# A change to a kernel

A Trainium2 kernel in raw Bass. Each change is traced through the code before it is run; then its result is given, and at the end why.

## The inputs

From the reference program:

~~~python
kernel_name = 'mk_seq_preln_d1_jaxref_r8_d6c5cf'
~~~

The reference program's inputs, by name, type and shape:

~~~text
L0_attn_x: float32 [16, 256, 128]
L0_attn_w_qkv: float32 [384, 128]
L0_attn_b_qkv: float32 [384]
L0_attn_w_proj: float32 [128, 128]
L0_attn_b_proj: float32 [128]
L0_ffn_Wqkv: float32 [6, 128, 3072]
L0_ffn_q_scale: float32 [6, 64]
L0_ffn_k_scale: float32 [6, 64]
L0_ffn_Wo: float32 [6, 1024, 128]
L0_ffn_ln_g: float32 [6, 128]
L0_ffn_ln_b: float32 [6, 128]
L0_ffn_W1: float32 [6, 128, 682]
L0_ffn_b1: float32 [6, 682]
L0_ffn_W2: float32 [6, 341, 128]
L0_ffn_b2: float32 [6, 128]
~~~

## The kernel

This version passes the check below. Parts that the changes do not touch are left out, as marked.

~~~python
from contextlib import ExitStack
import numpy as np
import concourse.bass as bass
from concourse import mybir
ALU = mybir.AluOpType
ACT = mybir.ActivationFunctionType
F32 = mybir.dt.float32
BF16 = mybir.dt.bfloat16
I32 = mybir.dt.int32
AX_X = mybir.AxisListType.X
P = 128
SEQS, N_TOK, DIM = 16, 256, 128
TOKENS = SEQS * N_TOK
DEPTH = 6
HEADS, DIM_HEAD = 16, 64
INNER = HEADS * DIM_HEAD
DIM_INNER = int(DIM * 4 * 2 / 3)
HEAD_DIM0 = DIM // HEADS
SCALE0 = HEAD_DIM0 ** -0.5
QK_SCALE = 8.0
WINDOW = 32
BLOCK_Q = 64
BLOCK_K = BLOCK_Q + WINDOW
BLOCKS = N_TOK // BLOCK_Q
PADDED = N_TOK + WINDOW
QUADS = 8
UNIT = 512
UNITS = TOKENS // UNIT
LN_EPS = 1e-5
RSQRT_MAGIC = 1597463007.0
NEWTON_OPS = 11
FIRST_N = 2
F_CHUNKS = [(c * P, min(P, DIM_INNER - c * P)) for c in range(-(-DIM_INNER // P))]
NF = len(F_CHUNKS)
DEEP_STEPS = [
    ([("PJ", 0)], [("PJ", 1)], []),
    ([("PJ", 2)], [("PJ", 3)], []),
    ([("PJ", 4)], [], [("V", 0)]),
    ([("PJ", 5)], [("V", 1)], [("V", 2)]),
    ([("PJ", 6)], [("TK", 0)], [("V", 3)]),
    ([("PJ", 7)], [("TQ", 0), ("TK", 1)], [("V", 4)]),
    ([("TQ", 1)], [("TK", 2), ("TQ", 2)], [("V", 5)]),
    ([("TK", 3)], [("V", 6), ("TQ", 3)], [("V", 7)]),
]
FIRST_STEPS = [
    ([("Q", 0)], [], []), ([("K", 0)], [], []), ([], [], [("V0", 0)]), ([], [], [("V0", 1)]),
    ([], [], [("V0", 2)]), ([], [], [("V0", 3)]), ([], [], []), ([], [], []),
]
STEPS = QUADS
EXP_LAG, PT_LAG, PV_LAG = 1, 2, 3
PROJECT_STEP = 3
INPUT_STEP = 4
DRAIN = PROJECT_STEP + 1
class Geometry:
    def __init__(self, first):
        self.first = first
        self.steps = FIRST_STEPS if first else DEEP_STEPS
        order = [item for step in self.steps for place in step for item in place]
        assert len(order) % 3 == 0
        self.order = order
        self.index = {item: j for j, item in enumerate(order)}
        self.act_index = {item: j for j, item in enumerate(i for i in order if i[0] != "V0")}
        self.dve_index = {item: j for j, item in enumerate(i for i in order if i[0] not in ("V", "Q", "K"))}
        self.acts, self.dves = len(self.act_index), len(self.dve_index)
        self.items = len(order)
        self.quads_per_out = 4 if first else 2
        self.outs = QUADS // self.quads_per_out
        self.chunks = 1 if first else INNER // P
        self.lead = WINDOW // 2 if first else WINDOW
class Buffers:
    pass
def counts(e, n, pers):
    if isinstance(n, int):
        c = {per: n * per for per in pers}
    else:
        c = {per: (e.snap(n * per) if per > 1 else n) for per in pers}
    return c, {per: v - per for per, v in c.items()}, {per: v + per for per, v in c.items()}
def bf16_parts_matmul(e, out, stat, moving, start, stop, skip=False):
    (sh, sl), (mh, ml) = stat, moving
    e.matmul(out, sh, mh, start=start, stop=False, skip_group_check=skip)
    e.matmul(out, sh, ml, start=False, stop=False, skip_group_check=skip)
    return e.matmul(out, sl, mh, start=False, stop=stop, skip_group_check=skip)
def rsqrt_op(e, i, x, y, a, src, floor, scale):
    if i == 0:
        return e.tensor_scalar(x, src, floor, scale, ALU.max, ALU.mult)
    if i == 1:
        return e.tensor_scalar(y.bitcast(I32), x.bitcast(I32), -0.5, RSQRT_MAGIC, ALU.mult, ALU.add)
    if i % 3 == 2:
        return e.tensor_tensor(a, y, y, ALU.mult)
    if i % 3 == 0:
        return e.scalar_tensor_tensor(a, a, -0.5, x, ALU.mult, ALU.mult)
    return e.scalar_tensor_tensor(y, a, 1.5, y, ALU.add, ALU.mult)
def quad_heads(g, m):
    t, quad = divmod(m, 4)
    if g.first:
        return t, 32 * quad, 32, [(r, 4 * quad + r) for r in range(4)]
    half, odd = divmod(quad, 2)
    return t, 64 * odd, 64, [(4 * half + j, 8 * half + 2 * j + odd) for j in range(4)]
class AttentionSems:
    def __init__(self, ctx, nc, tag):
        def sem(name):
            return ctx.enter_context(nc.semaphore(f"{tag}_{name}"))
        self.x_hi = sem("x_hi")
        self.x_lo = sem("x_lo")
        self.work_full = sem("work_full")
        self.work_read = sem("work_read")
        self.work_free = sem("work_free")
        self.rotated = sem("rotated")
        self.newton = sem("newton")
        self.k_scaled = sem("k_scaled")
        self.scores = sem("scores")
        self.row_max = sem("row_max")
        self.neg_max = sem("neg_max")
        self.exps = sem("exps")
        self.recip = sem("recip")
        self.probs = sem("probs")
        self.pt_full = sem("pt_full")
        self.pt_copied = sem("pt_copied")
        self.pv_full = sem("pv_full")
        self.out_hi = sem("out_hi")
        self.out_lo = sem("out_lo")
        self.proj_full = sem("proj_full")
        self.residual = sem("residual")
def pe_credit(e, g, s):
    e.sem_inc(s.work_full, FIRST_N * g.items)
    e.sem_inc(s.scores, FIRST_N * 8)
    e.sem_inc(s.pt_full, FIRST_N * 8)
    e.sem_inc(s.pv_full, FIRST_N * 8)
    e.sem_inc(s.proj_full, FIRST_N)
def act_credit(e, g, s):
    e.sem_inc(s.x_hi, FIRST_N * 2)
    e.sem_inc(s.work_read, FIRST_N * g.acts)
    e.sem_inc(s.exps, FIRST_N * 8)
    e.sem_inc(s.pt_copied, FIRST_N * 8)
    e.sem_inc(s.out_hi, FIRST_N * g.outs)
def dve_credit(e, g, s):
    e.sem_inc(s.x_lo, FIRST_N * 2)
    e.sem_inc(s.work_free, FIRST_N * g.dves)
    e.sem_inc(s.newton, FIRST_N * 2 * NEWTON_OPS)
    e.sem_inc(s.row_max, FIRST_N * 8)
    e.sem_inc(s.neg_max, FIRST_N * 8)
    e.sem_inc(s.recip, FIRST_N * 8)
    e.sem_inc(s.out_lo, FIRST_N * g.outs)
    e.sem_inc(s.residual, FIRST_N)
def pool_credit(e, g, s):
    e.sem_inc(s.rotated, FIRST_N * 8)
    e.sem_inc(s.k_scaled, FIRST_N * 4)
    e.sem_inc(s.probs, FIRST_N * 8)
def pe_item(e, g, s, b, item, c, nxt):
    kind, u = item
    j = g.index[item]
    bank = b.work[j % 3]
    before = g.order[j - 3]
    if before in g.dve_index:
        e.wait_ge(s.work_free, c[g.dves] + g.dve_index[before] + 1 - (g.dves if j < 3 else 0))
    else:
        e.wait_ge(s.work_read, c[g.acts] + g.act_index[before] + 1 - (g.acts if j < 3 else 0))
    if kind == "PJ":
        isq, t, half = u // 4, (u % 4) // 2, u % 2
        col = (0 if isq else INNER) + 512 * half
        tok = slice(g.lead + P * t, g.lead + P * (t + 1))
        for k, (xp, wp) in enumerate([(b.xh, b.wh), (b.xh, b.wl), (b.xl, b.wh)]):
            mm = e.matmul(bank[:, :], xp[:, nxt, tok], wp[:, col:col + 512], start=(k == 0), stop=(k == 2))
    elif kind == "V":
        blk, half = divmod(u, 2)
        col = 2 * INNER + 512 * half
        tok = slice(BLOCK_Q * blk, BLOCK_Q * blk + BLOCK_K)
        for k, (xp, wp) in enumerate([(b.xh, b.wh), (b.xh, b.wl), (b.xl, b.wh)]):
            mm = e.matmul(bank[0:BLOCK_K, :], xp[:, nxt, tok], wp[:, col:col + 512], start=(k == 0), stop=(k == 2))
    elif kind in ("TQ", "TK"):
        if kind == "TQ":
            e.wait_ge(s.rotated, c[8] + 4 + u + 1)
            src = b.rot[:, 4 + u, :]
        else:
            e.wait_ge(s.k_scaled, c[4] + u + 1)
            src = b.rot[:, u, :]
        for p in range(4):
            mm = e.transpose(bank[:, P * p:P * (p + 1)], src[:, P * p:P * (p + 1)], b.ident[:, :])
    elif kind in ("Q", "K"):
        col = 0 if kind == "Q" else DIM
        tok = slice(g.lead, g.lead + N_TOK)
        mm = e.matmul(bank[:, 0:N_TOK], b.w0[:, col:col + P], b.x0[:, nxt, tok], start=True, stop=True)
    else:
        tok = slice(BLOCK_Q * u, BLOCK_Q * u + BLOCK_K)
        mm = e.matmul(bank[0:BLOCK_K, 0:DIM], b.x0[:, nxt, tok], b.w0[:, 2 * DIM:3 * DIM], start=True, stop=True)
    mm.then_inc(s.work_full, 1)
def pe_scores(e, g, s, b, m, c, par):
    t, row, rows, heads = quad_heads(g, m)
    bank = b.scores[m % 2]
    e.wait_ge(s.exps, c[8] + m - 1)
    if m == 0 and g.first:
        e.wait_ge(s.work_read, c[g.acts] + g.acts)
    elif m == 0:
        e.wait_ge(s.work_free, c[g.dves] + max(g.dve_index[(k, u)] for k in ("TQ", "TK") for u in (0, 1)) + 1)
    elif m == 4 and not g.first:
        e.wait_ge(s.work_free, c[g.dves] + g.dves)
    mask = b.maskb[:, b.mask_of(g, t), :].unsqueeze(1).broadcast_to([P, 4, BLOCK_K])
    e.matmul(bank[:, 0:4 * BLOCK_K].rearrange("p (h k) -> p h k", h=4), b.identb[:, :], mask,
             start=True, stop=False, skip_group_check=True)
    r = slice(row, row + rows)
    for k in range(2):
        blk = 2 * t + k
        for j, (slot, _) in enumerate(heads):
            qs = slice(P * t + BLOCK_Q * k, P * t + BLOCK_Q * (k + 1))
            ks = slice(BLOCK_Q * blk, BLOCK_Q * blk + BLOCK_K)
            out = bank[64 * k:64 * k + 64, BLOCK_K * j:BLOCK_K * (j + 1)]
            stop = k == 1 and j == 3
            if g.first:
                last = e.matmul(out, b.q0[r, par, slot, qs], b.k0[r, par, ks], start=False, stop=stop, skip_group_check=True)
            else:
                last = bf16_parts_matmul(e, out, (b.qh[r, par, slot, qs], b.ql[r, par, slot, qs]),
                                         (b.kh[r, par, slot, ks], b.kl[r, par, slot, ks]), False, stop, skip=True)
    last.then_inc(s.scores, 1)
def pe_transpose_probs(e, g, s, b, m, c):
    e.wait_ge(s.probs, c[8] + m + 1)
    e.wait_ge(s.pt_copied, c[8] + m - 1)
    if m == 2:
        e.wait_ge(s.residual, c[1] + 0)
    for j in range(4):
        mm = e.transpose(b.pt[m % 2][0:BLOCK_K, P * j:P * (j + 1)], b.probs[:, m % 4, j, :], b.ident[:, :])
    mm.then_inc(s.pt_full, 1)
def pe_values(e, g, s, b, m, c, par):
    t, row, rows, heads = quad_heads(g, m)
    e.wait_ge(s.pt_copied, c[8] + m + 1)
    if m == 0:
        if g.first:
            e.wait_ge(s.work_free, c[g.dves] + g.dves)
        else:
            e.wait_ge(s.work_read, c[g.acts] + g.acts)
    if m % g.quads_per_out == 0:
        done = s.out_hi if g.first else s.out_lo
        e.wait_ge(done, c[g.outs] + m // g.quads_per_out)
    for k in range(2):
        blk = 2 * t + k
        for j, (slot, h) in enumerate(heads):
            probs = b.ptf[:, m % 2, P * j + BLOCK_Q * k:P * j + BLOCK_Q * (k + 1)]
            if g.first:
                col = 128 * j + row
                mm = e.matmul(b.out[row:row + 32, BLOCK_Q * k:BLOCK_Q * (k + 1)], b.v[:, par, blk, col:col + 32],
                              probs, start=(j == 0), stop=(j == 3))
            else:
                col = P * (slot % 4) + BLOCK_Q * k
                mm = e.matmul(b.out[row:row + 64, col:col + BLOCK_Q],
                              b.v[:, par, blk, DIM_HEAD * h:DIM_HEAD * (h + 1)], probs, start=True, stop=True)
    mm.then_inc(s.pv_full, 1)
def pe_project(e, g, s, b, c):
    out = b.pt[0][:, 0:N_TOK]
    if g.first:
        e.wait_ge(s.out_hi, c[g.outs] + g.outs)
        mm = e.matmul(out, b.wo0[:, :], b.ot[:, :], start=True, stop=True)
    else:
        e.wait_ge(s.out_lo, c[g.outs] + g.outs)
        for p in range(g.chunks):
            mm = bf16_parts_matmul(e, out, (b.woh[:, p, :], b.wol[:, p, :]), (b.oth[:, p, :], b.otl[:, p, :]),
                                   p == 0, p == g.chunks - 1)
    mm.then_inc(s.proj_full, 1)
def lagging(m, lag, c, cp, par, prev, cur):
    if m >= lag:
        return (m - lag, c, par) if cur else None
    return (m - lag + QUADS, cp, 1 - par) if prev else None
def pe_slot(e, g, s, b, n, par, prev, cur, nxt):
    c, cp, cn = counts(e, n, (g.items, g.acts, g.dves, 8, 4, 2, g.outs, 1))
    for m in range(STEPS if cur else DRAIN):
        places = g.steps[m] if nxt else ([], [], [])
        if nxt and m == 0:
            e.wait_ge(s.x_hi if g.first else s.x_lo, cn[2] + 2)
        for item in places[0]:
            pe_item(e, g, s, b, item, cn, 1 - par)
        if cur:
            pe_scores(e, g, s, b, m, c, par)
        quad = lagging(m, PT_LAG, c, cp, par, prev, cur)
        if quad:
            pe_transpose_probs(e, g, s, b, quad[0], quad[1])
        for item in places[1]:
            pe_item(e, g, s, b, item, cn, 1 - par)
        quad = lagging(m, PV_LAG, c, cp, par, prev, cur)
        if quad:
            pe_values(e, g, s, b, *quad)
        if prev and m == PROJECT_STEP:
            pe_project(e, g, s, b, cp)
        for item in places[2]:
            pe_item(e, g, s, b, item, cn, 1 - par)
def pe_first_items(e, g, s, b, n):
    c, _, _ = counts(e, n, (g.items, g.acts, g.dves, 8, 4, 2))
    e.wait_ge(s.x_hi if g.first else s.x_lo, c[2] + 2)
    for step in g.steps:
        for item in step[0] + step[1] + step[2]:
            pe_item(e, g, s, b, item, c, 0)
def act_input(e, g, s, b, n, seq, par):
    c, _, _ = counts(e, n, (g.items, g.acts, g.dves, 2))
    e.wait_ge(s.work_full, c[g.items] - g.items)
    if g.first:
        e.activation(b.x0[:, par, g.lead:g.lead + N_TOK], b.X[:, bass.ds(seq * N_TOK, N_TOK)], ACT.Copy).then_inc(s.x_hi, 2)
    else:
        e.activation(b.xh[0:64, par, g.lead:PADDED], b.X[0:64, bass.ds(seq * N_TOK, N_TOK)], ACT.Copy).then_inc(s.x_hi, 1)
        e.activation(b.xh[64:P, par, g.lead + 1:PADDED], b.X[64:P, bass.ds(seq * N_TOK, N_TOK - 1)], ACT.Copy).then_inc(s.x_hi, 1)
def dve_input(e, g, s, b, n, seq, par):
    if g.first:
        return
    c, _, _ = counts(e, n, (2,))
    a = g.lead
    for k, (r, d) in enumerate([(slice(0, 64), 0), (slice(64, P), 1)]):
        e.wait_ge(s.x_hi, c[2] + k + 1)
        e.tensor_tensor(b.xl[r, par, a + d:a + N_TOK], b.X[r, bass.ds(seq * N_TOK, N_TOK - d)],
                        b.xh[r, par, a + d:a + N_TOK], ALU.subtract).then_inc(s.x_lo, 1)
def act_item(e, g, s, b, item, c, nxt):
    kind, u = item
    j = g.index[item]
    bank = b.work[j % 3]
    if kind == "V0":
        return
    e.wait_ge(s.work_full, c[g.items] + j + 1)
    if kind == "PJ":
        if u >= 2:
            e.wait_ge(s.work_free, c[g.dves] + g.dve_index[("PJ", u - 2)] + 1)
        e.activation(b.sq[:, u % 2, :], bank[:, :], ACT.Square).then_inc(s.work_read, 1)
    elif kind == "V":
        blk, half = divmod(u, 2)
        e.activation(b.v[:, nxt, blk, 512 * half:512 * (half + 1)], bank[0:BLOCK_K, :], ACT.Copy).then_inc(s.work_read, 1)
    elif kind in ("TQ", "TK"):
        t, half = divmod(u, 2)
        dst, off = (b.qh, 0) if kind == "TQ" else (b.kh, g.lead)
        e.activation(dst[:, nxt, 4 * half:4 * half + 4, off + P * t:off + P * (t + 1)],
                     bank[:, :].rearrange("p (h t) -> p h t", h=4), ACT.Copy).then_inc(s.work_read, 1)
    elif kind == "Q":
        for r in range(4):
            op = e.activation(b.q0[:, nxt, r, :], bank[:, 0:N_TOK], ACT.Identity, bias=b.qbias[:, r:r + 1],
                              scale=b.rowmask[:, r:r + 1])
        op.then_inc(s.work_read, 1)
    else:
        e.activation(b.k0[:, nxt, g.lead:g.lead + N_TOK], bank[:, 0:N_TOK], ACT.Identity, bias=b.qkb[:, 1:2]).then_inc(s.work_read, 1)
def first_values(v, par, blk):
    flat = v[:, par, blk, 0:4 * (DIM + HEAD_DIM0)].rearrange("p (r x) -> p r x", r=4)
    return flat[:, :, 0:128].rearrange("p r (g y) -> p r g y", g=4)[:, :, :, 0:HEAD_DIM0]
def act_exp(e, g, s, b, m, c, par):
    t, row, rows, heads = quad_heads(g, m)
    if m == 0 and not g.first:
        e.wait_ge(s.newton, c[2 * NEWTON_OPS] + 2 * NEWTON_OPS)
    e.wait_ge(s.neg_max, c[8] + m + 1)
    e.wait_ge(s.pt_full, c[8] + m - 3)
    for j, (_, h) in enumerate(heads):
        scale = SCALE0 if g.first else b.rq[:, par, t * HEADS + h:t * HEADS + h + 1]
        op = e.activation(b.probs[:, m % 4, j, :], b.scores[m % 2][:, BLOCK_K * j:BLOCK_K * (j + 1)], ACT.Exp,
                          bias=b.nmax[:, m % 2, j:j + 1], scale=scale, accum_out=b.den[:, m % 4, j:j + 1])
    op.then_inc(s.exps, 1)
def act_copy_pt(e, g, s, b, m, c):
    e.wait_ge(s.pt_full, c[8] + m + 1)
    e.wait_ge(s.pv_full, c[8] + m - 1)
    e.activation(b.ptf[:, m % 2, :], b.pt[m % 2][0:BLOCK_K, :], ACT.Copy).then_inc(s.pt_copied, 1)
def out_views(g, b, i, part):
    t, half = divmod(i, 2)
    return (part[:, 4 * half:4 * half + 4, P * t:P * (t + 1)],
            b.out[:, :].rearrange("p (h t) -> p h t", h=4))
def act_out_hi(e, g, s, b, i, c):
    e.wait_ge(s.pv_full, c[8] + g.quads_per_out * (i + 1))
    if i == 0:
        e.wait_ge(s.proj_full, c[1] + 0)
    if g.first:
        e.activation(b.ot[:, P * i:P * (i + 1)], b.out[:, 0:P], ACT.Copy).then_inc(s.out_hi, 1)
    else:
        dst, src = out_views(g, b, i, b.oth)
        e.activation(dst, src, ACT.Copy).then_inc(s.out_hi, 1)
def out_number(g, quad):
    return quad // g.quads_per_out if (quad + 1) % g.quads_per_out == 0 else None
def act_slot(e, g, s, b, n, seq, par, prev, cur, nxt, with_input):
    c, cp, cn = counts(e, n, (g.items, g.acts, g.dves, 8, 4, 2, g.outs, 1, 2 * NEWTON_OPS))
    for m in range(STEPS if cur else DRAIN):
        places = g.steps[m] if nxt else ([], [], [])
        for item in places[0]:
            act_item(e, g, s, b, item, cn, 1 - par)
        quad = lagging(m, EXP_LAG, c, cp, par, prev, cur)
        if quad:
            act_exp(e, g, s, b, *quad)
        for item in places[1]:
            act_item(e, g, s, b, item, cn, 1 - par)
        quad = lagging(m, PT_LAG, c, cp, par, prev, cur)
        if quad:
            act_copy_pt(e, g, s, b, quad[0], quad[1])
        quad = lagging(m, PV_LAG, c, cp, par, prev, cur)
        if quad and out_number(g, quad[0]) is not None:
            act_out_hi(e, g, s, b, out_number(g, quad[0]), quad[1])
        for item in places[2]:
            act_item(e, g, s, b, item, cn, 1 - par)
        if with_input and m == INPUT_STEP:
            act_input(e, g, s, b, n + 2, seq + 2, par)
def act_first_items(e, g, s, b, n, seq):
    act_input(e, g, s, b, n, seq, 0)
    act_input(e, g, s, b, n + 1, seq + 1, 1)
    c, _, _ = counts(e, n, (g.items, g.acts, g.dves, 4, 1))
    for step in g.steps:
        for item in step[0] + step[1] + step[2]:
            act_item(e, g, s, b, item, c, 0)
def dve_item(e, g, s, b, item, c, nxt):
    kind, u = item
    j = g.index[item]
    bank = b.work[j % 3]
    if item not in g.dve_index:
        return
    if kind == "V0":
        e.wait_ge(s.work_full, c[g.items] + j + 1)
    else:
        e.wait_ge(s.work_read, c[g.acts] + g.act_index[item] + 1)
    if kind == "PJ":
        isq, t, half = u // 4, (u % 4) // 2, u % 2
        col = (0 if isq else 2 * HEADS) + HEADS * t + 8 * half
        e.tensor_reduce(b.ss[:, nxt, col:col + 8], b.sq[:, u % 2, :].rearrange("p (h d) -> p h d", h=8), AX_X, ALU.add)
        pj = bank[:, :].rearrange("p (h s d) -> p h s d", h=8, s=2)
        first = 0 if isq else 2
        cos = b.table[:, t, first, :].rearrange("p (s d) -> p s d", s=2).unsqueeze(1).broadcast_to([P, 8, 2, 32])
        sin = b.table[:, t, first + 1, :].rearrange("p (s d) -> p s d", s=2).unsqueeze(1).broadcast_to([P, 8, 2, 32])
        e.wait_ge(s.rotated, c[8] + u - 1)
        e.tensor_tensor(b.m1[:, u % 2, :].rearrange("p (h s d) -> p h s d", h=8, s=2), pj, cos, ALU.mult)
        e.tensor_tensor(b.m2[:, u % 2, :].rearrange("p (h s d) -> p h s d", h=8, s=2), pj[:, :, ::-1, :], sin,
                        ALU.mult).then_inc(s.work_free, 1)
    elif kind in ("TQ", "TK"):
        t, half = divmod(u, 2)
        hi, lo, off = (b.qh, b.ql, 0) if kind == "TQ" else (b.kh, b.kl, g.lead)
        where = (slice(None), nxt, slice(4 * half, 4 * half + 4), slice(off + P * t, off + P * (t + 1)))
        e.tensor_tensor(lo[where], bank[:, :].rearrange("p (h t) -> p h t", h=4), hi[where],
                        ALU.subtract).then_inc(s.work_free, 1)
    else:
        e.tensor_tensor(first_values(b.v, nxt, u), bank[0:BLOCK_K, 0:DIM].rearrange("p (g r d) -> p r g d", g=4, r=4),
                        b.vbias[:, :].rearrange("p (g r d) -> p r g d", g=4, r=4), ALU.add).then_inc(s.work_free, 1)
def dve_newton(e, g, s, b, i, c, nxt):
    isq, op = divmod(i, NEWTON_OPS)
    cols = slice(0, 2 * HEADS) if isq else slice(2 * HEADS, 4 * HEADS)
    if op == 0:
        last = g.dve_index[("PJ", 7 if isq else 3)]
        e.wait_ge(s.work_free, c[g.dves] + last + 1)
    e.wait_ge(s.newton, c[2 * NEWTON_OPS] + i)
    x, a = b.nx[:, cols], b.na[:, cols]
    y = b.rq[:, nxt, :] if isq else b.rk[:, :]
    scale = 1.0 / (QK_SCALE * QK_SCALE) if isq else 1.0
    rsqrt_op(e, op, x, y, a, b.ss[:, nxt, cols], 1e-24, scale).then_inc(s.newton, 1)
def dve_max(e, g, s, b, m, c, par):
    t, row, rows, heads = quad_heads(g, m)
    e.wait_ge(s.scores, c[8] + m + 1)
    e.tensor_reduce(b.rmax[:, m % 2, :], b.scores[m % 2][:, 0:4 * BLOCK_K].rearrange("p (h k) -> p h k", h=4),
                    AX_X, ALU.max).then_inc(s.row_max, 1)
    e.wait_ge(s.row_max, c[8] + m + 1)
    if g.first:
        e.tensor_scalar(b.nmax[:, m % 2, :], b.rmax[:, m % 2, :], -SCALE0, None, ALU.mult).then_inc(s.neg_max, 1)
    else:
        h0 = t * HEADS + heads[0][1]
        e.scalar_tensor_tensor(b.nmax[:, m % 2, :], b.rmax[:, m % 2, :], -1.0, b.rq[:, par, h0:h0 + 7:2],
                               ALU.mult, ALU.mult).then_inc(s.neg_max, 1)
def dve_recip(e, g, s, b, m, c):
    e.wait_ge(s.exps, c[8] + m + 1)
    e.reciprocal(b.rden[:, m % 4, :], b.den[:, m % 4, :]).then_inc(s.recip, 1)
def dve_out_lo(e, g, s, b, i, c):
    e.wait_ge(s.out_hi, c[g.outs] + i + 1)
    dst, src = out_views(g, b, i, b.otl)
    hi, _ = out_views(g, b, i, b.oth)
    e.tensor_tensor(dst, src, hi, ALU.subtract).then_inc(s.out_lo, 1)
def dve_residual(e, g, s, b, c, seq):
    e.wait_ge(s.proj_full, c[1] + 1)
    if g.first:
        x = b.X1[:, bass.ds(seq * N_TOK, N_TOK)]
        e.scalar_tensor_tensor(x, b.pt[0][:, 0:N_TOK], b.qkb[:, 2:3], x, ALU.add, ALU.add).then_inc(s.residual, 1)
    else:
        x = b.X[:, bass.ds(seq * N_TOK, N_TOK)]
        e.tensor_tensor(x, b.pt[0][:, 0:N_TOK], x, ALU.add).then_inc(s.residual, 1)
NEWTON_AT = {2: range(0, 5), 3: range(5, 11), 6: range(11, 17), 7: range(17, 22)}
def dve_slot(e, g, s, b, n, seq, par, prev, cur, nxt, with_input):
    c, cp, cn = counts(e, n, (g.items, g.acts, g.dves, 8, 4, 2, g.outs, 1, 2 * NEWTON_OPS))
    for m in range(STEPS if cur else DRAIN):
        places = g.steps[m] if nxt else ([], [], [])
        newton = list(NEWTON_AT.get(m, ())) if nxt and not g.first else []
        def step_newton():
            if newton:
                dve_newton(e, g, s, b, newton.pop(0), cn, 1 - par)
        if cur:
            dve_max(e, g, s, b, m, c, par)
        step_newton()
        for item in places[0]:
            dve_item(e, g, s, b, item, cn, 1 - par)
        step_newton()
        quad = lagging(m, EXP_LAG, c, cp, par, prev, cur)
        if quad:
            dve_recip(e, g, s, b, quad[0], quad[1])
        step_newton()
        for item in places[1]:
            dve_item(e, g, s, b, item, cn, 1 - par)
        step_newton()
        quad = lagging(m, PV_LAG, c, cp, par, prev, cur)
        if quad and not g.first and out_number(g, quad[0]) is not None:
            dve_out_lo(e, g, s, b, out_number(g, quad[0]), quad[1])
        step_newton()
        for item in places[2]:
            dve_item(e, g, s, b, item, cn, 1 - par)
        if prev and m == PROJECT_STEP:
            dve_residual(e, g, s, b, cp, seq - 1)
        if with_input and m == INPUT_STEP:
            dve_input(e, g, s, b, n + 2, seq + 2, par)
        while newton:
            step_newton()
def dve_first_items(e, g, s, b, n, seq):
    dve_input(e, g, s, b, n, seq, 0)
    dve_input(e, g, s, b, n + 1, seq + 1, 1)
    c, _, _ = counts(e, n, (g.items, g.acts, g.dves, 8, 4, 2 * NEWTON_OPS))
    for m, step in enumerate(g.steps):
        for item in step[0] + step[1] + step[2]:
            dve_item(e, g, s, b, item, c, 0)
        if not g.first:
            for i in NEWTON_AT.get(m, ()):
                dve_newton(e, g, s, b, i, c, 0)
def pool_rotate(e, g, s, b, u, c):
    e.wait_ge(s.work_free, c[g.dves] + g.dve_index[("PJ", u)] + 1)
    e.wait_ge(s.work_full, c[g.items] + g.index[("TQ", u - 4) if u >= 4 else ("TK", u)] + 1 - g.items)
    e.tensor_tensor(b.rot[:, u, :], b.m1[:, u % 2, :], b.m2[:, u % 2, :], ALU.add).then_inc(s.rotated, 1)
def pool_scale_k(e, g, s, b, u, c):
    if u == 0:
        e.wait_ge(s.newton, c[2 * NEWTON_OPS] + NEWTON_OPS)
        e.wait_ge(s.rotated, c[8] + 4)
    t, half = divmod(u, 2)
    rk = b.rk[:, t * HEADS + 8 * half:t * HEADS + 8 * half + 8].unsqueeze(2).broadcast_to([P, 8, DIM_HEAD])
    v = b.rot[:, u, :].rearrange("p (h d) -> p h d", h=8)
    e.tensor_tensor(v, v, rk, ALU.mult).then_inc(s.k_scaled, 1)
def pool_normalise(e, g, s, b, m, c):
    e.wait_ge(s.recip, c[8] + m + 1)
    p = b.probs[:, m % 4, :, :]
    e.tensor_tensor(p, p, b.rden[:, m % 4, :].unsqueeze(2).broadcast_to([P, 4, BLOCK_K]), ALU.mult).then_inc(s.probs, 1)
SCALE_K_AT = {3: (0, 1), 4: (2,), 5: (3,)}
def pool_items(e, g, s, b, m, c):
    if g.first:
        return
    for u in SCALE_K_AT.get(m, ()):
        pool_scale_k(e, g, s, b, u, c)
    for kind, u in g.steps[m][0] + g.steps[m][1] + g.steps[m][2]:
        if kind == "PJ":
            pool_rotate(e, g, s, b, u, c)
def pool_slot(e, g, s, b, n, prev, cur, nxt):
    c, cp, cn = counts(e, n, (g.items, g.acts, g.dves, 8, 4, 2 * NEWTON_OPS))
    for m in range(STEPS if cur else DRAIN):
        quad = lagging(m, EXP_LAG, c, cp, 0, prev, cur)
        if quad:
            pool_normalise(e, g, s, b, quad[0], quad[1])
        if nxt:
            pool_items(e, g, s, b, m, cn)
def pool_first_items(e, g, s, b, n):
    c, _, _ = counts(e, n, (g.items, g.acts, g.dves, 8, 4, 2 * NEWTON_OPS))
    for m in range(STEPS):
        pool_items(e, g, s, b, m, c)
def sequences(e, first_n, slot):
    slot(first_n, 0, 0, False, True, True, True)
    with e.Fori(0, (SEQS - 4) // 2) as i:
        for k in range(2):
            seq = e.snap(i * 2 + k + 1)
            slot(e.snap(first_n + seq), seq, 1 - k, True, True, True, True)
    for seq in range(SEQS - 3, SEQS + 1):
        slot(first_n + seq, seq, seq % 2, True, seq < SEQS, seq < SEQS - 1, seq < SEQS - 2)
def pe_attention(e, g, s, b, n):
    pe_first_items(e, g, s, b, n)
    sequences(e, n, lambda n, seq, par, prev, cur, nxt, inp: pe_slot(e, g, s, b, n, par, prev, cur, nxt))
def act_attention(e, g, s, b, n):
    act_first_items(e, g, s, b, n, 0)
    sequences(e, n, lambda n, seq, par, prev, cur, nxt, inp: act_slot(e, g, s, b, n, seq, par, prev, cur, nxt, inp))
def dve_attention(e, g, s, b, n):
    dve_first_items(e, g, s, b, n, 0)
    sequences(e, n, lambda n, seq, par, prev, cur, nxt, inp: dve_slot(e, g, s, b, n, seq, par, prev, cur, nxt, inp))
def pool_attention(e, g, s, b, n):
    pool_first_items(e, g, s, b, n)
    sequences(e, n, lambda n, seq, par, prev, cur, nxt, inp: pool_slot(e, g, s, b, n, prev, cur, nxt))
class FfnSems:
    def __init__(self, ctx, nc, tag):
        def sem(name):
            return ctx.enter_context(nc.semaphore(f"{tag}_{name}"))
        self.shifted = sem("shifted")
        self.mean = sem("mean")
        self.centred = sem("centred")
        self.squares = sem("squares")
        self.variance = sem("variance")
        self.newton = sem("newton")
        self.diag = sem("diag")
        self.rstd = sem("rstd")
        self.normed = sem("normed")
        self.affine = sem("affine")
        self.up_full = sem("up_full")
        self.gelu = sem("gelu")
        self.gated = sem("gated")
        self.down_full = sem("down_full")
        self.residual = sem("residual")
def pe_ffn_credit(e, s):
    e.sem_inc(s.mean, UNITS)
    e.sem_inc(s.variance, UNITS)
    e.sem_inc(s.rstd, UNITS)
    e.sem_inc(s.up_full, NF * UNITS)
    e.sem_inc(s.down_full, UNITS)
def act_ffn_credit(e, s):
    e.sem_inc(s.shifted, UNITS)
    e.sem_inc(s.affine, UNITS)
    e.sem_inc(s.gelu, NF * UNITS)
def dve_ffn_credit(e, s):
    e.sem_inc(s.centred, UNITS)
    e.sem_inc(s.newton, NEWTON_OPS + 1)
    e.sem_inc(s.diag, UNITS)
    e.sem_inc(s.normed, UNITS)
    e.sem_inc(s.gated, NF * UNITS)
    e.sem_inc(s.residual, UNITS)
def pool_ffn_credit(e, s):
    e.sem_inc(s.squares, UNITS)
def unit(a, u):
    return a[:, bass.ds(u * UNIT, UNIT)]
def norm_source(b, plain, u):
    return unit(b.X1, u) if plain else b.xs[:, u % 2, :]
def stats_act(e, s, b, layer):
    base = layer * UNITS + UNITS
    for u in range(UNITS):
        e.wait_ge(s.centred, base + u - 1)
        e.activation(b.xs[0:64, u % 2, :], b.X[0:64, u * UNIT:(u + 1) * UNIT], ACT.Copy)
        dst = b.xs[64:P, u % 2, :].rearrange("p (q t) -> p q t", t=N_TOK)
        src = b.X[64:P, u * UNIT:(u + 1) * UNIT].rearrange("p (q t) -> p q t", t=N_TOK)
        e.activation(dst[:, :, 1:N_TOK], src[:, :, 0:N_TOK - 1], ACT.Copy).then_inc(s.shifted, 1)
def stats_pe(e, s, b, base, plain):
    for u in range(UNITS + 1):
        if u < UNITS:
            if not plain:
                e.wait_ge(s.shifted, base + u + 1)
            e.wait_ge(s.centred, base + u - 1)
            e.matmul(b.bank[u % 2][:, :], b.inv_dim[:, :], norm_source(b, plain, u), start=True, stop=True).then_inc(s.mean, 1)
        if u >= 1:
            e.wait_ge(s.squares, base + u)
            for t in range(4):
                v = 4 * (u - 1) + t
                mm = e.matmul(b.bank[2][:, v:v + 1], b.sqc[:, (u - 1) % 2, P * t:P * (t + 1)], b.inv_dim[:, 0:1],
                              start=True, stop=True)
            mm.then_inc(s.variance, 1)
def stats_dve(e, s, b, base, plain):
    for u in range(UNITS):
        e.wait_ge(s.mean, base + u + 1)
        if u == 0:
            e.wait_ge(s.normed, base + 0)
        e.tensor_tensor(unit(b.xc, u), norm_source(b, plain, u), b.bank[u % 2][:, :], ALU.subtract).then_inc(s.centred, 1)
def stats_pool(e, s, b, base):
    for u in range(UNITS):
        e.wait_ge(s.centred, base + u + 1)
        e.wait_ge(s.variance, base + u - 1)
        e.tensor_tensor(b.sqc[:, u % 2, :], unit(b.xc, u), unit(b.xc, u), ALU.mult).then_inc(s.squares, 1)
def rstd_dve(e, s, b, base, base_newton):
    e.wait_ge(s.variance, base + UNITS)
    e.tensor_scalar(b.var[:, :], b.bank[2][:, 0:4 * UNITS], LN_EPS, None, ALU.add).then_inc(s.newton, 1)
    for i in range(NEWTON_OPS):
        e.wait_ge(s.newton, base_newton + i + 1)
        rsqrt_op(e, i, b.nx[:, 0:32], b.rstd[:, :], b.na[:, 0:32], b.var[:, :], 0.0, 1.0).then_inc(s.newton, 1)
def norm_dve_diag(e, s, b, base, base_newton, u, par):
    e.wait_ge(s.newton, base_newton + NEWTON_OPS + 1)
    e.wait_ge(s.rstd, base - 1)
    e.tensor_tensor(b.diag[:, par, :, :], b.ident[:, :].unsqueeze(1).broadcast_to([P, 4, P]),
                    b.rstd[:, bass.ds(u * 4, 4)].unsqueeze(2).broadcast_to([P, 4, P]), ALU.mult).then_inc(s.diag, 1)
def norm_pe(e, s, b, base, par):
    e.wait_ge(s.diag, base + 1)
    e.wait_ge(s.normed, base - 1)
    e.matmul(b.bank[7 * par][:, :], b.ones[:, :], b.diag[:, par, :, :].rearrange("p a b -> p (a b)"), start=True, stop=True).then_inc(s.rstd, 1)
def norm_dve(e, s, b, base, u, par, dst):
    e.wait_ge(s.rstd, base + 1)
    e.tensor_tensor(unit(dst, u), unit(b.xc, u), b.bank[7 * par][:, :], ALU.mult).then_inc(s.normed, 1)
def affine_act(e, s, b, base, base3, u, par):
    e.wait_ge(s.normed, base + 1)
    e.wait_ge(s.up_full, base3 - NF)
    e.activation(b.xn[:, par, :], unit(b.xc, u), ACT.Identity, bias=b.vec[:, 1:2], scale=b.vec[:, 0:1]).then_inc(s.affine, 1)
def up_pe(e, s, b, base, base3, par):
    e.wait_ge(s.affine, base + 1)
    for c, (at, size) in enumerate(F_CHUNKS):
        ring = (par + c) % 2
        e.wait_ge(s.gated, base3 + c - 1)
        for k, off in enumerate((DIM_INNER, 0)):
            mm = e.matmul(b.bank[1 + 2 * ring + k][0:size, :], b.w1[:, off + at:off + at + size], b.xn[:, par, :],
                          start=True, stop=True)
        mm.then_inc(s.up_full, 1)
def gelu_act(e, s, b, base3, par):
    for c, (at, size) in enumerate(F_CHUNKS):
        ring = (par + c) % 2
        e.wait_ge(s.up_full, base3 + c + 1)
        e.wait_ge(s.gated, base3 + c - 1)
        e.activation(b.ge[0:size, ring, :], b.bank[1 + 2 * ring][0:size, :], ACT.Gelu,
                     bias=b.vec[0:size, 5 + c:6 + c]).then_inc(s.gelu, 1)
def gate_dve(e, s, b, base, base3, par):
    e.wait_ge(s.down_full, base - 1)
    for c, (at, size) in enumerate(F_CHUNKS):
        ring = (par + c) % 2
        e.wait_ge(s.gelu, base3 + c + 1)
        e.scalar_tensor_tensor(b.h[0:size, par, c, :], b.bank[2 + 2 * ring][0:size, :], b.vec[0:size, 2 + c:3 + c],
                               b.ge[0:size, ring, :], ALU.add, ALU.mult).then_inc(s.gated, 1)
def down_pe(e, s, b, base, base3, par):
    e.wait_ge(s.gated, base3 + NF)
    e.wait_ge(s.residual, base - 1)
    for c, (at, size) in enumerate(F_CHUNKS):
        mm = e.matmul(b.bank[5 + par][:, :], b.w2[0:size, c, :], b.h[0:size, par, c, :], start=(c == 0), stop=(c == NF - 1))
    mm.then_inc(s.down_full, 1)
def down_dve(e, s, b, base, u, par):
    e.wait_ge(s.down_full, base + 1)
    x = unit(b.X, u)
    e.scalar_tensor_tensor(x, b.bank[5 + par][:, :], b.vec[:, 8:9], x, ALU.add, ALU.add).then_inc(s.residual, 1)
def ffn_units(e, base, step):
    def at(u):
        return e.snap(base + u), e.snap(base * NF + u * NF)
    for u in (-2, -1, 0):
        step(u, u % 2, at, u)
    with e.Fori(0, (UNITS - 4) // 2) as i:
        for k in range(2):
            step(e.snap(i * 2 + k + 1), 1 - k, at, 1)
    for u in range(UNITS - 3, UNITS + 1):
        step(u, u % 2, at, u)
def pe_ffn(e, s, b, base):
    def step(u, par, at, k):
        if 0 <= k < UNITS:
            up_pe(e, s, b, *at(u), par)
        if k + 2 < UNITS:
            norm_pe(e, s, b, at(e.snap(u + 2))[0], par)
        if k >= 1:
            down_pe(e, s, b, *at(e.snap(u - 1)), 1 - par)
    ffn_units(e, base, step)
def act_ffn(e, s, b, base):
    def step(u, par, at, k):
        if 0 <= k + 1 < UNITS:
            v = e.snap(u + 1)
            affine_act(e, s, b, *at(v), v, 1 - par)
        if 0 <= k < UNITS:
            gelu_act(e, s, b, at(u)[1], par)
    ffn_units(e, base, step)
def dve_ffn(e, s, b, base, base_newton):
    def step(u, par, at, k):
        if 0 <= k + 1 < UNITS:
            v = e.snap(u + 1)
            norm_dve(e, s, b, at(v)[0], v, 1 - par, b.xc)
        if k + 2 < UNITS:
            v = e.snap(u + 2)
            norm_dve_diag(e, s, b, at(v)[0], base_newton, v, par)
        if 0 <= k < UNITS:
            gate_dve(e, s, b, *at(u), par)
        if k >= 1:
            v = e.snap(u - 1)
            down_dve(e, s, b, at(v)[0], v, 1 - par)
    ffn_units(e, base, step)
def build(nc, x_t, w0, wo0, vec0, vbias, masks, ident, inv_dim, ones, rope, rowmask, wqkv, qks, wo, w1, w2, vecs, out_t):
    with ExitStack() as ctx:
        def sb(name, shape, dt=F32):
            return ctx.enter_context(nc.sbuf_tensor(name, shape, dt))
        def sem(name):
            return ctx.enter_context(nc.semaphore(name))
        b = Buffers()
        b.bank = [ctx.enter_context(nc.psum_tensor(f"bank{i}", [P, 512], F32)) for i in range(8)]
# ... lines 743 to 745 left out
        W_ATT = 3 * INNER + INNER
# ... lines 747 to 800 left out
        def pair(a, at, n=2):
            return a[:, at:at + n * UNIT].rearrange("p (s t) -> p s t", s=n)
# ... lines 803 to 817 left out
            def _(sp):
                for dst, src in loads:
                    sp.dma_start(dst, src).then_inc(loaded, 16)
            @block.gpsimd
            def _(pool):
                pool.memset(kbuf[:, :], 0.0)
                pool.memset(xbuf[:, :], 0.0)
            @block.vector
            def _(dve):
                dve.wait_ge(loaded, 16 * len(loads))
                dve.tensor_copy(b.identb[:, :], b.ident[:, :])
                dve.tensor_copy(b.maskb[:, :, :], maskf)
                dve.tensor_tensor(b.qbias[:, :], b.rowmask[:, :], b.qkb[:, 0:1].broadcast_to([P, 4]), ALU.mult)
        def load_attention_weights(sp, layer):
            sp.dma_start(watt_f[:, 0:3 * INNER], wqkv[layer, :, :].rearrange("a p d -> p (a d)")).then_inc(att_loaded, 16)
            sp.dma_start(watt_f[:, 3 * INNER:].rearrange("p (c d) -> p c d", c=INNER // P),
                         wo[layer, :, :].rearrange("a (c p) d -> p (a c) d", p=P)).then_inc(att_loaded, 16)
            sp.dma_start(qks_sb[:, :, :], qks[layer, :, :, :].rearrange("a p k d -> p (a k) d")).then_inc(att_loaded, 16)
        def load_ffn_weights(sp, layer):
            sp.dma_start(wffn[:, 0:2 * DIM_INNER], w1[layer, :, :].rearrange("a p d -> p (a d)")).then_inc(ffn_loaded, 16)
            sp.dma_start(b.w2, w2[layer, :, :].rearrange("a (c p) d -> p (a c) d", p=P)).then_inc(ffn_loaded, 16)
        w_hi, w_ready = sem("w_hi"), sem("w_ready")
        def split_weights(pool, layer):
            pool.wait_ge(att_loaded, layer * 48 + 48)
            if not isinstance(layer, int):
                pool.wait_ge(s1.residual, layer * SEQS + FIRST_N)
            pool.tensor_tensor(b.table[:, :, :, :], rope_sb[:, :, :, :],
                               qks_sb[:, :, :].unsqueeze(1).broadcast_to([P, 2, 4, DIM_HEAD]), ALU.mult)
            pool.tensor_copy(watt[0][:, :], watt_f[:, :]).then_inc(w_hi, 1)
            pool.wait_ge(w_hi, layer + 1)
            pool.tensor_tensor(watt[1][:, :], watt_f[:, :], watt[0][:, :], ALU.subtract).then_inc(w_ready, 1)
# ... lines 849 to 852 left out
                def _(pe):
                    pe_ffn_credit(pe, s)
                    stats_pe(pe, s, b, UNITS, True)
                    for u in range(UNITS):
                        norm_pe(pe, s, b, UNITS + u, u % 2)
                @block.scalar
                def _(act):
                    act.sem_inc(s.squares, UNITS)
                    for u in range(UNITS):
                        act.wait_ge(s.centred, UNITS + u + 1)
                        act.wait_ge(s.variance, UNITS + u - 1)
                        act.activation(b.sqc[:, u % 2, :], unit(b.xc, u), ACT.Square).then_inc(s.squares, 1)
                if with_split:
                    @block.gpsimd
                    def _(pool):
                        split_weights(pool, 0)
                @block.vector
                def _(dve):
                    dve_ffn_credit(dve, s)
                    stats_dve(dve, s, b, UNITS, True)
                    rstd_dve(dve, s, b, UNITS, NEWTON_OPS + 1)
                    norm_dve_diag(dve, s, b, UNITS, NEWTON_OPS + 1, 0, 0)
                    for u in range(UNITS):
                        if u + 1 < UNITS:
                            norm_dve_diag(dve, s, b, UNITS + u + 1, NEWTON_OPS + 1, u + 1, (u + 1) % 2)
                        norm_dve(dve, s, b, UNITS + u, u, u % 2, b.X)
# ... lines 879 to 881 left out
            def _(dve):
                dve.memset(vbuf[:, :], 0.0)
# ... lines 884 to 886 left out
            def _(sp):
                load_attention_weights(sp, bass.ds(0, 1))
            @block.tensor
            def _(pe):
                pe_credit(pe, g0, s0)
                pe_attention(pe, g0, s0, b, FIRST_N)
            @block.scalar
            def _(act):
                act_credit(act, g0, s0)
                act_attention(act, g0, s0, b, FIRST_N)
            @block.vector
            def _(dve):
                dve_credit(dve, g0, s0)
                dve_attention(dve, g0, s0, b, FIRST_N)
            @block.gpsimd
            def _(pool):
                pool_credit(pool, g0, s0)
                pool_attention(pool, g0, s0, b, FIRST_N)
# ... lines 905 to 910 left out
            def _(dve):
                dve.memset(kbuf[:, :], 0.0)
                dve.memset(xbuf[:, :], 0.0)
        with nc.Block() as block:
            @block.sync
            def _(sp):
                with sp.Fori(0, DEPTH - 1) as l:
                    sp.wait_ge(f1.residual, l * UNITS + UNITS)
                    load_ffn_weights(sp, bass.ds(l, 1))
                    sp.wait_ge(w_ready, l + 1)
                    load_attention_weights(sp, bass.ds(l + 1, 1))
                sp.wait_ge(f1.residual, DEPTH * UNITS)
                load_ffn_weights(sp, bass.ds(DEPTH - 1, 1))
            @block.tensor
            def _(pe):
                pe_credit(pe, g1, s1)
                pe_ffn_credit(pe, f1)
                with pe.Fori(0, DEPTH) as l:
                    pe.wait_ge(w_ready, l + 1)
                    pe_attention(pe, g1, s1, b, pe.snap(l * SEQS + FIRST_N))
                    base = pe.snap(l * UNITS + UNITS)
                    stats_pe(pe, f1, b, base, False)
                    pe.wait_ge(ffn_loaded, l * 32 + 32)
                    pe_ffn(pe, f1, b, base)
            @block.scalar
            def _(act):
                act_credit(act, g1, s1)
                act_ffn_credit(act, f1)
                with act.Fori(0, DEPTH) as l:
                    act.wait_ge(f1.residual, l * UNITS + UNITS)
                    act_attention(act, g1, s1, b, act.snap(l * SEQS + FIRST_N))
                    act.wait_ge(s1.residual, l * SEQS + SEQS + FIRST_N)
                    act.activation(b.xs[64:P, :, :].rearrange("p s (q t) -> p (s q) t", t=N_TOK)[:, :, 0:1],
                                   b.ident[64:P, 0:4].unsqueeze(2), ACT.Copy, scale=0.0).then_inc(xs_zero, 1)
                    stats_act(act, f1, b, l)
                    act.wait_ge(vec_ready, l + 1)
                    act_ffn(act, f1, b, act.snap(l * UNITS + UNITS))
# ... lines 948 to 963 left out
            def _(pool):
                pool_credit(pool, g1, s1)
                pool_ffn_credit(pool, f1)
                with pool.Fori(0, DEPTH - 1) as l:
                    pool_attention(pool, g1, s1, b, pool.snap(l * SEQS + FIRST_N))
                    stats_pool(pool, f1, b, pool.snap(l * UNITS + UNITS))
                    split_weights(pool, pool.snap(l + 1))
                pool_attention(pool, g1, s1, b, (DEPTH - 1) * SEQS + FIRST_N)
                stats_pool(pool, f1, b, DEPTH * UNITS)
# ... lines 973 to 975 left out
            def _(dve):
                for u in range(UNITS):
                    dve.tensor_tensor(unit(b.X1, u), unit(b.X1, u), unit(b.X, u), ALU.add).then_inc(summed, 1)
            @block.sync
            def _(sp):
                for u in range(UNITS):
                    sp.wait_ge(summed, u + 1)
                    sp.dma_start(unit(out_t, u), unit(b.X1, u)).then_inc(stored, 16)
                sp.wait_ge(stored, 16 * UNITS)
# ... lines 985 to 1016 left out
def kernel(L0_attn_x, L0_attn_w_qkv, L0_attn_b_qkv, L0_attn_w_proj, L0_attn_b_proj, L0_ffn_Wqkv,
# ... lines 1018 to 1021 left out
    def arr(a):
        return np.ascontiguousarray(np.asarray(a))
# ... lines 1024 to 1047 left out
    args = {k: nc.dram_tensor(f"in_{k}", v.shape, mybir.dt.from_np(v.dtype), kind="ExternalInput").ap()
            for k, v in arrays.items()}
    out = nc.dram_tensor("out_t", (DIM, TOKENS), F32, kind="ExternalOutput").ap()
# ... lines 1051 to 1054 left out
~~~

## The check

Each version is built for the chip and then run in the instruction-level simulator with its race detector on. The run must end, and the outputs must be finite and agree with the reference within bounds. A version can fail by a data race, a semaphore race, a deadlock, NaN or inf, wrong values, a read of memory that it has not written, or a refusal by the build. The simulator fills memory that was never written with NaN and refuses most reads of bytes that still belong to an earlier tile.

## Change 1, to the kernel above

~~~diff
--- before.py
+++ after.py
@@ -35,21 +35,21 @@
 DEEP_STEPS = [
     ([("PJ", 0)], [("PJ", 1)], []),
     ([("PJ", 2)], [("PJ", 3)], []),
-    ([("PJ", 4)], [], [("V", 0)]),
-    ([("PJ", 5)], [("V", 1)], [("V", 2)]),
-    ([("PJ", 6)], [("TK", 0)], [("V", 3)]),
+    ([("PJ", 4)], [], []),
+    ([("PJ", 5)], [], [("V", 0), ("V", 1)]),
+    ([("PJ", 6)], [("TK", 0), ("V", 2)], [("V", 3)]),
     ([("PJ", 7)], [("TQ", 0), ("TK", 1)], [("V", 4)]),
     ([("TQ", 1)], [("TK", 2), ("TQ", 2)], [("V", 5)]),
     ([("TK", 3)], [("V", 6), ("TQ", 3)], [("V", 7)]),
 ]
 FIRST_STEPS = [
-    ([("Q", 0)], [], []), ([("K", 0)], [], []), ([], [], [("V0", 0)]), ([], [], [("V0", 1)]),
-    ([], [], [("V0", 2)]), ([], [], [("V0", 3)]), ([], [], []), ([], [], []),
+    ([("Q", 0)], [], []), ([("K", 0)], [], []), ([], [], []), ([], [], [("V0", 0)]),
+    ([], [], [("V0", 1)]), ([], [], [("V0", 2)]), ([], [], [("V0", 3)]), ([], [], []),
 ]
 STEPS = QUADS
-EXP_LAG, PT_LAG, PV_LAG = 1, 2, 3
-PROJECT_STEP = 3
-INPUT_STEP = 4
+EXP_LAG, PT_LAG, PV_LAG = 1, 3, 4
+PROJECT_STEP = 4
+INPUT_STEP = 5
 DRAIN = PROJECT_STEP + 1
 class Geometry:
     def __init__(self, first):
@@ -460,7 +460,7 @@
     else:
         x = b.X[:, bass.ds(seq * N_TOK, N_TOK)]
         e.tensor_tensor(x, b.pt[0][:, 0:N_TOK], x, ALU.add).then_inc(s.residual, 1)
-NEWTON_AT = {2: range(0, 5), 3: range(5, 11), 6: range(11, 17), 7: range(17, 22)}
+NEWTON_AT = {2: range(0, 6), 3: range(6, 11), 6: range(11, 17), 7: range(17, 22)}
 def dve_slot(e, g, s, b, n, seq, par, prev, cur, nxt, with_input):
     c, cp, cn = counts(e, n, (g.items, g.acts, g.dves, 8, 4, 2, g.outs, 1, 2 * NEWTON_OPS))
     for m in range(STEPS if cur else DRAIN):
@@ -520,7 +520,7 @@
     e.wait_ge(s.recip, c[8] + m + 1)
     p = b.probs[:, m % 4, :, :]
     e.tensor_tensor(p, p, b.rden[:, m % 4, :].unsqueeze(2).broadcast_to([P, 4, BLOCK_K]), ALU.mult).then_inc(s.probs, 1)
-SCALE_K_AT = {3: (0, 1), 4: (2,), 5: (3,)}
+SCALE_K_AT = {3: (0,), 4: (1,), 5: (2, 3)}
 def pool_items(e, g, s, b, m, c):
     if g.first:
         return
~~~

### Trace

1. The hunks, in order.
- `DEEP_STEPS`: V0 moves to step 3, V1 to place 2 of step 3, V2 to place 1 of step 4. This touches the `work` banks by `j % 3`, `work_full`, `work_read`, `work_free` and `b.v`.
- `FIRST_STEPS`: each V0 item moves one step later.
- Lags: PT 2→3, PV 3→4, `PROJECT_STEP` 3→4, `INPUT_STEP` 4→5, DRAIN becomes 5. These touch `probs`, `pt`, `ptf`, `out`, `oth`/`otl`/`ot`, X and xh/xl.
- `NEWTON_AT`: op 5 moves from step 3 to step 2.
- `SCALE_K_AT`: u=1 moves to step 4 and u=2 to step 5.

2. Item order. The deep list is now PJ0..PJ5 = 0..5, V0 6, V1 7, PJ6 8, TK0 9, V2 10, V3 11, PJ7 12, TQ0 13, TK1 14, V4 15, TQ1 16, TK2 17, TQ2 18, V5 19, TK3 20, V6 21, TQ3 22, V7 23. That is 24 items, so `len(order) % 3 == 0` holds. All indices come from `Geometry`, and ACT, DVE and PE all walk places 0, 1, 2 in that order, so increments still match indices. The first list keeps its six items and their order.

3. Do the changed bank predecessors deadlock? PJ5 (j=5) waits PJ2, DVE step 1. V0 (6) waits PJ3, DVE step 1. V1 (7) waits PJ4, DVE step 2. PJ6 (8) waits PJ5, DVE step 3. TK0 (9) waits V0 and V2 (10) waits V1, both ACT step 3. V3 (11) waits PJ6, DVE step 4 place 0; that needs ACT's Square in step 4 place 0 and `rotated` at c+5 (PJ4, Pool step 2). DVE's step 4 begins with `dve_max(4)`, whose scores PE issues before V3. From j=12 on, the predecessors within a step are earlier places or earlier steps. No cycle appears.

4. Does V overwrite values still being read? `lagging` gives previous quads parity `1 - par`, the same half of `b.v` that `act_item` writes as `nxt`. With PV_LAG 4, previous quads 4..7 are read in PE steps 0..3. V0 stands in step 3 place 2, after `pe_values` of quad 7. ACT writes only after `e.wait_ge(s.work_full, c[g.items] + j + 1)`, which V0's matmul increments; the Trainium skill's tensor engine page says MATMULs start and complete in program order. So the last read precedes the write. Leaving V0 at step 2 would have broken this; the hunk moves it. First layer: V0 item 0 is likewise in step 3 place 2, and DVE's write waits on `work_full`. Closed.

5. `probs`, four slots, with a longer hold. Exp of quad q waits `pt_full` at c[8]+q-3, hence transposes of quads up to q-4, the slot's former holder. At ACT step m, q = m-1 needs the transpose of m-5; PE issued it in step m-2. Quad 0 in step 1 needs the previous quad 4, transposed in step 7 of the slot before. No deadlock, no overwrite. `rden[q%4]`: the reciprocal of q+4 waits exp q+4, which waits transpose q, which waits `probs` q+1. Closed by that chain.

6. `pt` and `ptf`. Transpose q waits `pt_copied` at q-1, so copy q-2 is done; ACT made it one step earlier. Copy q waits `pv_full` q-1, so values q-2 are done; with q = m-3 those are PE step m-1. Values q wait for copy q, ACT step m-1.

7. Project shares `pt[0]`. Quad 0 is transposed into it in step 3; `pe_values(0)` in step 4 waits `pt_copied` at c[8]+1, then project writes the bank. Quad 2, the next user, comes in step 5 and has `if m == 2: e.wait_ge(s.residual, c[1] + 0)`; DVE's residual stands in step 4. For the first sequence c[1]=2, met by the credit of `FIRST_N`. A middle sequence n waits n, the increment of n-1. In the drain slot steps 0..4 run, quad 7 is at step 3, and project at step 4 is included. Nothing is truncated.

8. `out` and `oth`/`otl`. Deep outputs finish at quads 1, 3, 5, 7, steps 5, 7, 1, 3. Values of even quads wait `out_lo`, produced on DVE a step earlier. Project in step 4 waits all outputs, the last in DVE step 3. The next `oth` write, i=0 in step 5, waits `proj_full` c[1]+0, the previous project. In step 7 PE runs V6 and TQ3, then values of quad 3; none needs a DVE item behind `dve_out_lo` of that step. First layer: `ot` is written at steps 3 and 7 with project at 4, covered by `out_hi` and the same `proj_full` wait.

9. Input at step 5. `act_input` for n+2 waits work_full (n+1)*items, so sequence n's items that read x[par] are done. PE reads it only after `x_lo` (or `x_hi`) at the next slot's step 0. The residual writes sequence seq-1 of X, the input reads seq+2: disjoint.

10. Newton. 6+5+6+5 = 22 ops in order. Op 0 in step 2 waits PJ3, DVE step 1. Each op waits `newton` c+i. The five calls plus the closing `while` issue all six. `rk` is rewritten only after the previous TK3 was consumed by DVE in an earlier slot, and TK3 waited `k_scaled` for u=3.

11. Scaling. Pool step 3 runs u=0 after the 11th Newton op (DVE step 3) and `rotated` c+4; u=1..3 follow on Pool. TK0 in PE step 4 needs u=0 (Pool 3), TK1 in step 5 needs u=1 (Pool 4), TK2 and TK3 in steps 6 and 7 need u=2, 3 (Pool 5). Does scaling delay a rotation that Newton needs? PJ5's DVE work needs only `rotated` c+4, met by PJ0..PJ3 in Pool steps 0 and 1, so Newton proceeds. In the `*_first_items` prologue the same chain holds: PJ7 needs PJ5's rotation, Pool step 3, after Newton step 3 on DVE.

12. Left-out lines include constants and buffer setup; the diff changes no shape or allocation, and the printed rings keep their sizes. The riskiest access is the V write to `b.v[:, nxt]` against the previous sequence's quad 7; placement in step 3 after `pe_values`, with ACT's `work_full` wait, closes it. The schedule shifts consistently by one step, and no fault was found. The forecast is a pass.

Verdict before the run: it passes the check (chance of passing: 93 in 100).

### Result

The version passed the check.

## Why change 1 passed

A near version deadlocked:

~~~text
DeadlockException: Deadlock detected!
simulate(): machine quiescent with 13 timeline(s) still parked — deadlock:
  Core 0: DVE waits for an instruction of its own.
  The program has branches, so an instruction said to be still to come may never run.
  Core 0: DVE is stuck at I-9084 (RegisterAlu, just before kernel.py:85): deep_work_free (Sem145) is 50 and must be >= 52. DVE I-8864 (TensorTensor, kernel.py:413) adds 1 on each pass of its loop, and DVE is stuck in that loop at I-9084; 95 more instructions would add to it.
[cut]
~~~

From that version to this one:

~~~diff
--- before.py
+++ after.py
@@ -37,6 +37,6 @@
     ([("PJ", 2)], [("PJ", 3)], []),
     ([("PJ", 4)], [], []),
-    ([("PJ", 5)], [("TK", 0)], [("V", 0), ("V", 1)]),
-    ([("PJ", 6)], [("V", 2)], [("V", 3)]),
+    ([("PJ", 5)], [], [("V", 0), ("V", 1)]),
+    ([("PJ", 6)], [("TK", 0), ("V", 2)], [("V", 3)]),
     ([("PJ", 7)], [("TQ", 0), ("TK", 1)], [("V", 4)]),
     ([("TQ", 1)], [("TK", 2), ("TQ", 2)], [("V", 5)]),
@@ -461,5 +461,5 @@
         x = b.X[:, bass.ds(seq * N_TOK, N_TOK)]
         e.tensor_tensor(x, b.pt[0][:, 0:N_TOK], x, ALU.add).then_inc(s.residual, 1)
-NEWTON_AT = {1: range(0, 2), 2: range(2, 11), 6: range(11, 17), 7: range(17, 22)}
+NEWTON_AT = {2: range(0, 6), 3: range(6, 11), 6: range(11, 17), 7: range(17, 22)}
 def dve_slot(e, g, s, b, n, seq, par, prev, cur, nxt, with_input):
     c, cp, cn = counts(e, n, (g.items, g.acts, g.dves, 8, 4, 2, g.outs, 1, 2 * NEWTON_OPS))
@@ -521,5 +521,5 @@
     p = b.probs[:, m % 4, :, :]
     e.tensor_tensor(p, p, b.rden[:, m % 4, :].unsqueeze(2).broadcast_to([P, 4, BLOCK_K]), ALU.mult).then_inc(s.probs, 1)
-SCALE_K_AT = {3: (0,), 4: (1, 2), 5: (3,)}
+SCALE_K_AT = {3: (0,), 4: (1,), 5: (2, 3)}
 def pool_items(e, g, s, b, m, c):
     if g.first:
~~~

The easiest place to break is DVE's own order around Newton op 0. `dve_newton` has op 0 wait for `c[g.dves] + last + 1`, with `last` the `dve_index` of `("PJ", 3)`, which is 3. DVE itself makes that increment, in step 1: PJ2 in place 0, PJ3 in place 1. `NEWTON_AT = {2: range(0, 6), ...` first calls op 0 in step 2, after both.

The near version had `1: range(0, 2)`. In `dve_slot` the first `step_newton()` follows `dve_max` and precedes `places[0]`, so op 0 stood before PJ2 and PJ3 on the same in-order queue. The message's numbers fit: `dves` is 16, the slot with n = 2 prepares n = 3, c is 48; PJ0 and PJ1 of step 0 give 50, and op 0 needs 48 + 4 = 52. "DVE waits for an instruction of its own" states the cycle. The prologue escaped, since `dve_first_items` runs a step's items before its Newton ops.

The deciding rule comes from the code and the message: a wait must not precede, on its own queue, the increments it needs. The near version's other two hunks are not needed for this stop; whether they hold alone is not run.

On a chip. No chip run of this version is shown, and a pass in the simulator leaves that open.

The trace in hindsight. The forecast was right. Step 10 decided the place where the near version failed: "Op 0 in step 2 waits PJ3, DVE step 1". Step 4 has a false clause: "Leaving V0 at step 2 would have broken this". Previous quads 4 to 7 have t = 1 and read `blk` 2 and 3, while V0 writes `blk` 0 (also in the first layer); the first overlap is V4, in step 5, after quad 7's values in step 3. Step 12 ranks the risk on that false premise, though the `work_full` wait it cites does order the write. Step 6 also has a wrong count: copy q-2 stands in ACT step q+1 and transpose q in PE step q+3, so "ACT made it one step earlier" should say two; the `pt_copied` wait orders them either way. The Newton placement was the tighter point. The pass settles the simulated order of the lagged rings; no verdict rested on a left-out line.

To carry over. When work is moved between steps of a hand-scheduled loop, check each wait on a semaphore the same engine increments: the increments it needs must stand earlier in that engine's order, down to the place within the step.
